# A change to a kernel

A Trainium2 kernel in Tile for eight cores. Each change is traced through the code before it is run; then its result is given, and at the end why.

## The inputs

From the reference program:

~~~python
kernel_name = 'mk_flamingo_gated_d1_seqx_r4_7b7fe6'
~~~

The reference program's inputs, by name, type and shape, before any split over the cores:

~~~text
x: bfloat16 [2, 1024, 256]
ctx_768: bfloat16 [2, 154, 192]
g_xattn: bfloat16 [1]
g_ffn: bfloat16 [1]
L0_xattn_Wq: bfloat16 [256, 1024]
L0_xattn_Wk: bfloat16 [192, 1024]
L0_xattn_Wv: bfloat16 [192, 1024]
L0_xattn_Wo: bfloat16 [1024, 256]
L0_xattn_bo: bfloat16 [256]
L0_ffn_ln_gamma: bfloat16 [256]
L0_ffn_ln_beta: bfloat16 [256]
L0_ffn_router_w: bfloat16 [8, 256]
L0_ffn_gate_up_w: bfloat16 [8, 1024, 256]
L0_ffn_down_w: bfloat16 [8, 256, 512]
~~~

## The kernel

This version passes the check below.

~~~python
import math
from concourse import dve_ops, mybir
from concourse.masks import make_identity, make_upper_triangular
AF = mybir.ActivationFunctionType
ALU = mybir.AluOpType
AX = mybir.AxisListType
BF = mybir.dt.bfloat16
F32 = mybir.dt.float32
I32 = mybir.dt.int32
ET = mybir.EngineType
GROUPS = [list(range(8))]
CORES = ("core_a", "core_b", "hbm")
def input_shard_spec():
    return {
        "x": ("core_a", ("core_b", "hbm"), None),
        "ctx_768": ("core_a", None, None),
        "L0_ffn_gate_up_w": (None, CORES, None),
        "L0_ffn_down_w": (None, CORES, None),
    }
def kernel(tc, ins, outs):
    nc = tc.nc
    out = outs[0]
    pe, act, dve, pool = nc.tensor, nc.scalar, nc.vector, nc.gpsimd
    with tc.sbuf_pool(name="sb", bufs=1) as sb, tc.sbuf_pool(name="wk", bufs=2) as wk, \
            tc.psum_pool(name="ps", bufs=1) as ps:
        def bank(dt=F32):
            return ps.tile([128, 512 if dt == F32 else 1024], dt, name="ps_a", tag="a", bufs=7)
        def half(dt=F32):
            return ps.tile([128, 256 if dt == F32 else 512], dt, name="ps_h", tag="a", bufs=7)
        x_sb = sb.tile([128, 2, 256], BF, name="x_sb")
        c_sb = sb.tile([77, 2, 192], BF, name="c_sb")
        wq = sb.tile([128, 2, 1024], BF, name="wq")
        wkk = sb.tile([96, 2, 1024], BF, name="wkk")
        wv = sb.tile([96, 2, 1024], BF, name="wv")
        wo = sb.tile([128, 8, 256], BF, name="wo")
        wg = sb.tile([128, 8, 256], BF, name="wg")
        wd = sb.tile([128, 2, 512], BF, name="wd")
        rw = sb.tile([8, 256], BF, name="rw")
        bob = sb.tile([128, 256], BF, name="bob")
        gab = sb.tile([128, 256], BF, name="gab")
        beb = sb.tile([128, 256], BF, name="beb")
        gg = sb.tile([128, 2], BF, name="gg")
        def row(name, n):
            return ins[name][:].rearrange("(o d) -> o d", o=1).to_broadcast([128, n])
        nc.sync.dma_start(out=x_sb[:], in_=ins["x"][0].rearrange("(t p) d -> p t d", p=128))
        nc.scalar.dma_start(out=c_sb[:], in_=ins["ctx_768"][0].rearrange("(c p) d -> p c d", p=77))
        nc.sync.dma_start(out=wkk[:], in_=ins["L0_xattn_Wk"][:, :].rearrange("(c p) d -> p c d", p=96))
        nc.scalar.dma_start(out=wq[:], in_=ins["L0_xattn_Wq"][:, :].rearrange("(c p) d -> p c d", p=128))
        nc.sync.dma_start(out=wg[:], in_=ins["L0_ffn_gate_up_w"][:, :, :].rearrange("e f d -> f e d"))
        nc.scalar.dma_start(out=wv[:], in_=ins["L0_xattn_Wv"][:, :].rearrange("(c p) d -> p c d", p=96))
        nc.sync.dma_start(out=wd[:], in_=ins["L0_ffn_down_w"][:, :, :].rearrange("(b e) d f -> (e d) b f", b=2))
        nc.sync.dma_start(out=wo[:], in_=ins["L0_xattn_Wo"][:, :].rearrange("(c p) d -> p c d", p=128))
        nc.sync.dma_start(out=gg[:, 0:1], in_=row("g_xattn", 1))
        nc.sync.dma_start(out=gg[:, 1:2], in_=row("g_ffn", 1))
        nc.sync.dma_start(out=bob[:], in_=row("L0_xattn_bo", 256))
        nc.sync.dma_start(out=rw[:], in_=ins["L0_ffn_router_w"][:, :])
        nc.sync.dma_start(out=gab[:], in_=row("L0_ffn_ln_gamma", 256))
        nc.sync.dma_start(out=beb[:], in_=row("L0_ffn_ln_beta", 256))
        every = [sb.tile([128, 8, 2, 384], BF, name=f"every{q}") for q in range(4)]
        sent = [sb.tile([128, 2, 384], BF, name=f"sent{q}") for q in range(4)]
        gat = [sb.tile([128, 8, 256], BF, name=f"gat{t}") for t in range(2)]
        of = out[:, :, :].rearrange("b (r t p) d -> t p (b r) d", r=4, t=2, p=128)
        cm = tc.collective(replica_groups=GROUPS, sems=6,
                           shared_outs=[e[:] for e in every] + [g[:] for g in gat])
        with cm as cc, tc.manual_schedule(engines={ET.PE, ET.Activation, ET.DVE, ET.Pool}):
            warm = sb.tile([128, 512], BF, name="warm")
            dve.memset(warm[:], 0.0)
            wact = sb.tile([128, 1], F32, name="wact")
            act.activation(wact[:], warm[:, 0:1], AF.Exp)
            ident = sb.tile([128, 128], BF, name="ident")
            make_identity(nc, ident[:])
            mhalf = sb.tile([128, 2], F32, name="mhalf")
            dve.memset(mhalf[:], -0.5)
            ctxT = sb.tile([96, 2, 160], BF, name="ctxT")
            dve.memset(ctxT[:, :, 154:160], 0.0)
            kT = sb.tile([128, 8, 160], BF, name="kT")
            dve.memset(kT[:, :, 154:160], 0.0)
            vA = sb.tile([128, 16, 65], BF, name="vA")
            dve.memset(vA[:, :, 64:65], 1.0)
            vR = sb.tile([128, 4, 65], BF, name="vR")
            dve.memset(vR[:, :, 64:65], 0.0)
            for j in range(4):
                dve.memset(vR[32 * j:32 * j + 26, :, 64:65], 1.0)
            onec = sb.tile([128, 1], BF, name="onec")
            dve.memset(onec[:], 1.0)
            fourc = sb.tile([128, 1], BF, name="fourc")
            dve.memset(fourc[:], 4.0)
            top2 = sb.tile([128, 2, 8], F32, name="top2")
            dve.memset(top2[:], 3e38)
            def busy(n):
                wm = bank()
                for i in range(n):
                    pe.matmul(wm[:], warm[:, 0:128], warm[:], start=True, stop=True)
            busy(6)
            st = sb.tile([128, 2, 6], F32, name="st0")
            mv = sb.tile([128, 2, 2], F32, name="mv0")
            for t in range(2):
                dve.bn_stats(out=st[:, t, :], in_=x_sb[:, t, :])
            for t in range(2):
                dve.bn_aggr(out=mv[:, t, :], in_=st[:, t, :])
            ve = sb.tile([128, 2], F32, name="ve0")
            dve.tensor_scalar(out=ve[:], in0=mv[:, :, 1], scalar1=1e-5, scalar2=None, op0=ALU.add)
            rs = sb.tile([128, 2], F32, name="rs0")
            pool.tensor_tensor(out=rs[:], in0=ve[:], in1=mhalf[:], op=ALU.pow)
            tp = half(BF)
            for c in range(2):
                for k in range(2):
                    pe.transpose(tp[0:96, k * 256 + c * 78:k * 256 + c * 78 + 77],
                                 c_sb[:, c, k * 96:(k + 1) * 96], ident[0:77, 0:77])
            for c in range(2):
                dve.tensor_copy(
                    out=ctxT[:, :, c * 77:c * 77 + 77],
                    in_=tp[0:96, 0:512].rearrange("p (k n) -> p k n", k=2)[:, :, c * 78:c * 78 + 77])
            busy(1)
            upper = sb.tile([128, 128], BF, name="upper")
            make_upper_triangular(nc, upper[:], val=1.0, diag=True)
            iota_f = sb.tile([128, 128], BF, name="iota_f")
            iota_i = sb.tile([128, 128], I32, name="iota_i")
            pool.iota(iota_i[:], pattern=[[1, 128]], base=1, channel_multiplier=0)
            pool.tensor_copy(out=iota_f[:], in_=iota_i[:])
            iota_p = sb.tile([128, 1], F32, name="iota_p")
            iota_j = sb.tile([128, 1], I32, name="iota_j")
            pool.iota(iota_j[:], pattern=[[1, 1]], base=1, channel_multiplier=1)
            pool.tensor_copy(out=iota_p[:], in_=iota_j[:])
            NH = 3
            xe_sb, hd_sb = [], []
            for i in range(NH):
                xe_sb.append(sb.tile([128, 2, 128], BF, name=f"xe{i}"))
                hd_sb.append(sb.tile([128, 128, 4], BF, name=f"hd{i}"))
                pool.memset(hd_sb[i][:], 0.0)
            def project_k(g):
                p_ = bank()
                n = min(3, 8 - 3 * g)
                for i in range(n):
                    p = 3 * g + i
                    for k in range(2):
                        pe.matmul(p_[:, i * 154:(i + 1) * 154], wkk[:, k, p * 128:(p + 1) * 128],
                                  ctxT[:, k, 0:154], start=(k == 0), stop=(k == 1))
                act.activation(kT[:, 3 * g:3 * g + n, 0:154],
                               p_[:, 0:n * 154].rearrange("p (a n) -> p a n", a=n), AF.Copy)
            xnT = sb.tile([128, 2, 256], BF, name="xnT")
            xn = sb.tile([128, 2, 256], BF, name="xn")
            qT = sb.tile([128, 8, 256], BF, name="qT")
            def project_q(t, g, on_act):
                ts = slice(t * 128, (t + 1) * 128)
                p_ = bank()
                for i in range(4):
                    p = 4 * g + i
                    for k in range(2):
                        pe.matmul(p_[:, i * 128:(i + 1) * 128], wq[:, k, p * 128:(p + 1) * 128],
                                  xnT[:, k, ts], start=(k == 0), stop=(k == 1))
                dst, src = qT[:, 4 * g:4 * g + 4, ts], p_[:].rearrange("p (a n) -> p a n", a=4)
                if on_act:
                    act.activation(dst, src, AF.Copy, scale=0.125)
                else:
                    dve.tensor_scalar(out=dst, in0=src, scalar1=0.125, scalar2=None, op0=ALU.mult)
            def project_v(hf):
                p_ = bank()
                for k in range(2):
                    pe.matmul(p_[:], ctxT[:, k, 0:128], wv[:, k, hf * 512:(hf + 1) * 512],
                              start=(k == 0), stop=(k == 1))
                dve.tensor_copy(out=vA[:, hf * 8:hf * 8 + 8, 0:64], in_=p_[:].rearrange("p (h c) -> p h c", h=8))
            def project_rest():
                p_ = bank()
                for hf in range(2):
                    for j in range(4):
                        c0 = hf * 512 + j * 128
                        for k in range(2):
                            pe.matmul(p_[32 * j:32 * j + 32, hf * 128:hf * 128 + 128], ctxT[:, k, 128:160],
                                      wv[:, k, c0:c0 + 128], start=(k == 0), stop=(k == 1))
                dve.tensor_copy(out=vR[:, :, 0:64], in_=p_[:, 0:256].rearrange("p (a c) -> p a c", a=4))
            def flip_gate_up(q, on_act):
                tp = half(BF)
                for i in range(2):
                    for k in range(2):
                        pe.transpose(tp[:, (2 * i + k) * 128:(2 * i + k + 1) * 128],
                                     wg[:, 2 * q + i, k * 128:(k + 1) * 128], ident[:])
                dst, src = sent[q][:, :, 0:256], tp[:, 0:512].rearrange("p (e n) -> p e n", e=2)
                if on_act:
                    act.activation(dst, src, AF.Copy)
                else:
                    dve.tensor_copy(out=dst, in_=src)
            def flip_down(b, on_act):
                tp = half(BF)
                for j in range(4):
                    pe.transpose(tp[:, j * 128:(j + 1) * 128], wd[:, b, j * 128:(j + 1) * 128], ident[:])
                tv = tp[:, 0:512].rearrange("p (j e d) -> p e j d", j=4, e=4)
                for q in range(2):
                    dst = sent[2 * b + q][:, :, 256:384].rearrange("p e (j d) -> p e j d", j=4)
                    if on_act:
                        act.activation(dst, tv[:, 2 * q:2 * q + 2], AF.Copy)
                    else:
                        dve.tensor_copy(out=dst, in_=tv[:, 2 * q:2 * q + 2])
            def send_weights(q):
                n = cc.remote_dma_broadcast_einops(every[q][:], sent[q][:], remote_sem=cc.sems[q],
                                                   repeat="R p e f -> S p R e f")
                cc.wait_inc(cc.sems[q], n, acquire=[every[q][:]])
            PTs = [sb.tile([128, 2, 2, 4, 128], BF, name=f"PT{t}") for t in range(2)]
            PRs = [sb.tile([128, 2, 2, 128], BF, name=f"PR{t}") for t in range(2)]
            def scores_rest(t):
                ts = slice(t * 128, (t + 1) * 128)
                R = [bank() for _ in range(2)]
                for p in range(8):
                    j, g2 = p % 4, p // 4
                    for s in range(2):
                        pe.matmul(R[s][32 * j:32 * j + 32, g2 * 128:(g2 + 1) * 128],
                                  kT[64 * s:64 * s + 64, p, 128:160], qT[64 * s:64 * s + 64, p, ts],
                                  start=True, stop=True)
                for s in range(2):
                    act.activation(PRs[t][:, s].rearrange("p a n -> p (a n)"), R[s][:, 0:256], AF.Exp)
            def scores(t, g2):
                ts = slice(t * 128, (t + 1) * 128)
                S = [bank() for _ in range(2)]
                for i in range(4):
                    p = 4 * g2 + i
                    for s in range(2):
                        pe.matmul(S[s][:, i * 128:(i + 1) * 128], kT[64 * s:64 * s + 64, p, 0:128],
                                  qT[64 * s:64 * s + 64, p, ts], start=True, stop=True)
                for s in range(2):
                    act.activation(PTs[t][:, g2, s].rearrange("p a n -> p (a n)"), S[s][:], AF.Exp)
            tg = sb.tile([128, 2], F32, name="tg")
            rT = sb.tile([128, 2, 8], BF, name="rT")
            xb = sb.tile([128, 2, 256], F32, name="xb")
            lb = sb.tile([128, 8], F32, name="lb")
            beT = sb.tile([128, 256], BF, name="beT")
            def small_vectors():
                tp = half(BF)
                for k in range(2):
                    pe.transpose(tp[:, k * 16:k * 16 + 8], rw[:, k * 128:(k + 1) * 128], ident[0:8, 0:8])
                tpv = tp[:, 0:32].rearrange("p (k n) -> p k n", k=2)
                dve.tensor_copy(out=rT[:], in_=tpv[:, :, 0:8])
                tp = half(BF)
                for k in range(2):
                    pe.transpose(tp[:, k * 128:(k + 1) * 128], beb[:, k * 128:(k + 1) * 128], ident[:])
                act.activation(beT[:], tp[:, 0:256], AF.Copy)
            def router_bias():
                B = half()
                for k in range(2):
                    pe.matmul(B[:, 0:8], beT[:, k * 128:(k + 1) * 128], rT[:, k, :], start=(k == 0), stop=(k == 1))
                act.activation(lb[:], B[:, 0:8], AF.Copy)
            bt = sb.tile([128, 256], F32, name="bt")
            def add_bias():
                pool.tensor_scalar(out=bt[:], in0=bob[:], scalar1=tg[:, 0:1], scalar2=None, op0=ALU.mult)
                for t in range(2):
                    pool.tensor_tensor(out=xb[:, t, :], in0=bt[:], in1=x_sb[:, t, :], op=ALU.add)
            x1s = [sb.tile([128, 256], F32, name=f"x1_{t}") for t in range(2)]
            ons = [sb.tile([128, 16, 64], BF, name=f"on{t}") for t in range(2)]
            oTs = [sb.tile([128, 8, 128], BF, name=f"oT{t}") for t in range(2)]
            rcs = sb.tile([128, 2, 16], F32, name="rcs")
            def attend(t):
                on, oT, rc = ons[t], oTs[t], rcs[:, t]
                onf = on[:].rearrange("p h c -> p (h c)")
                on5 = on[:].rearrange("p (g j s) c -> p g j s c", g=2, j=4)
                for j in range(4):
                    O = bank()
                    for i in range(4):
                        g, s = divmod(i, 2)
                        pe.matmul(O[:, i * 65:i * 65 + 65], PTs[t][:, g, s, j, :], vA[:, 8 * g + 2 * j + s, :],
                                  start=(i == 0), stop=False, skip_group_check=True)
                    for i in range(4):
                        g, s = divmod(i, 2)
                        pe.matmul(O[:, i * 65:i * 65 + 65], PRs[t][32 * j:32 * j + 32, s, g, :],
                                  vR[32 * j:32 * j + 32, i, :], start=False, stop=(i == 3), skip_group_check=True)
                    yield
                    Ov = O[:, 0:260].rearrange("p (g s c) -> p g s c", g=2, s=2)
                    dve.reciprocal(out=rc[:, 4 * j:4 * j + 4].rearrange("p (g s) -> p g s", g=2), in_=Ov[:, :, :, 64])
                    if t == 1 and j % 2 == 0:
                        for i in range(4):
                            act.activation(on5[:, i // 2, j, i % 2], O[:, i * 65:i * 65 + 64], AF.Copy,
                                           scale=rc[:, 4 * j + i:4 * j + i + 1])
                        yield
                        continue
                    dve.tensor_tensor(out=on5[:, :, j], in0=Ov[:, :, :, 0:64],
                                      in1=rc[:, 4 * j:4 * j + 4].rearrange("p (g s) -> p g s", g=2)[:, :, :, None]
                                      .to_broadcast([128, 2, 2, 64]), op=ALU.mult)
                    yield
                for hf in range(2):
                    tp = half(BF)
                    for c in range(4):
                        c4 = 4 * hf + c
                        pe.transpose(tp[:, c * 128:(c + 1) * 128], onf[:, c4 * 128:(c4 + 1) * 128], ident[:])
                    if t == 1 and hf == 0:
                        act.activation(oT[:, 4 * hf:4 * hf + 4].rearrange("p a n -> p (a n)"), tp[:, 0:512], AF.Copy)
                    else:
                        dve.tensor_copy(out=oT[:, 4 * hf:4 * hf + 4].rearrange("p a n -> p (a n)"), in_=tp[:, 0:512])
                    yield
            xf = sb.tile([128, 2, 256], BF, name="xf")
            xg = sb.tile([128, 2, 256], BF, name="xg")
            xgT = sb.tile([128, 2, 256], BF, name="xgT")
            xz = sb.tile([128, 2, 256], F32, name="xz")
            st1 = sb.tile([128, 2, 6], F32, name="st1")
            mv1 = sb.tile([128, 2, 2], F32, name="mv1")
            ve1 = sb.tile([128, 2, 2], F32, name="ve1")
            rr = sb.tile([128, 2, 2], F32, name="rr")
            lc = sb.tile([128, 2, 8], F32, name="lc")
            top = sb.tile([128, 2, 8], F32, name="top")
            nm = sb.tile([128, 2], F32, name="nm")
            ex = sb.tile([128, 2, 8], F32, name="ex")
            sm = sb.tile([128, 2], F32, name="sm")
            rest = sb.tile([128, 2, 8], F32, name="rest")
            mask = sb.tile([128, 2, 8], BF, name="mask")
            pos = sb.tile([128, 2, 8], F32, name="pos")
            posb = sb.tile([128, 2, 8], BF, name="posb")
            pr = sb.tile([128, 2, 8], F32, name="pr")
            cnt = sb.tile([1, 24], I32, name="cnt")
            ST = sb.tile([128, 2, 8, 128], BF, name="ST")
            flat = "p t e -> p (t e)"
            def logits(t, do, f32_bank=None, b16_bank=None):
                W = half() if f32_bank is None else f32_bank
                for c in range(8):
                    do(pe, lambda: pe.matmul(W[:, 0:256], oTs[t][:, c, :], wo[:, c, :], start=(c == 0), stop=(c == 7)))
                yield
                x1 = x1s[t]
                do(dve, lambda: dve.scalar_tensor_tensor(out=x1[:], in0=W[:, 0:256], scalar=tg[:, 0:1],
                                                         in1=xb[:, t, :], op0=ALU.mult, op1=ALU.add))
                do(dve, lambda: dve.bn_stats(out=st1[:, t], in_=x1[:]))
                do(dve, lambda: dve.bn_aggr(out=mv1[:, t], in_=st1[:, t]))
                do(dve, lambda: dve.scalar_tensor_tensor(out=xg[:, t], in0=x1[:], scalar=mv1[:, t, 0:1], in1=gab[:],
                                                         op0=ALU.subtract, op1=ALU.mult))
                do(dve, lambda: dve.tensor_scalar(out=ve1[:, t, 0:1], in0=mv1[:, t, 1:2], scalar1=1e-5, scalar2=None,
                                                  op0=ALU.add))
                do(dve, lambda: dve.tensor_scalar(out=ve1[:, t, 1:2], in0=mv1[:, t, 1:2], scalar1=1.0 + 1e-5,
                                                  scalar2=1e-10, op0=ALU.mult, op1=ALU.add))
                do(pool, lambda: pool.tensor_tensor(out=rr[:, t], in0=ve1[:, t], in1=mhalf[:], op=ALU.pow))
                yield
                tp = half(BF) if b16_bank is None else b16_bank
                for k in range(2):
                    do(pe, lambda: pe.transpose(tp[:, k * 128:(k + 1) * 128], xg[:, t, k * 128:(k + 1) * 128], ident[:]))
                yield
                do(dve, lambda: dve.tensor_copy(out=xgT[:, t], in_=tp[:, 0:256]))
                yield
                L = half() if f32_bank is None else f32_bank
                for k in range(2):
                    do(pe, lambda: pe.matmul(L[:, 0:8], xgT[:, t, k * 128:(k + 1) * 128], rT[:, k, :], start=(k == 0),
                                             stop=(k == 1)))
                yield
                do(dve, lambda: dve.scalar_tensor_tensor(out=lc[:, t], in0=L[:, 0:8], scalar=rr[:, t, 1:2], in1=lb[:],
                                                         op0=ALU.mult, op1=ALU.add))
                yield
            flags = [sb.tile([1, 1], I32, name=f"flag{t}") for t in range(2)]
            def check_range(t):
                cl = wk.tile([128, 16], F32, name="cl")
                gd = wk.tile([128, 16], BF, name="gd")
                dve.tensor_scalar(out=cl[:], in0=rcs[:, t], scalar1=1e-30, scalar2=1e20, op0=ALU.max, op1=ALU.min)
                yield
                dve.tensor_tensor(out=gd[:], in0=cl[:], in1=rcs[:, t], op=ALU.is_equal)
                yield
                F = half()
                pe.matmul(F[0:1, 0:16], onec[:], gd[:], start=True, stop=True)
                yield
                dve.tensor_reduce(out=flags[t][:], in_=F[0:1, 0:16], axis=AX.X, op=ALU.min)
                yield
            sP = sb.tile([128, 2, 160], BF, name="sP")
            sT = sb.tile([128, 2, 256], BF, name="sT")
            sm3 = sb.tile([128, 6], F32, name="sm3")
            def attend_less_max(t):
                order = tc.alloc_semaphore(f"order{t}")
                slow = ps.tile([128, 512], F32, name="ps_y", tag="y", bufs=1)
                slow_b = ps.tile([128, 1024], BF, name="ps_yb", tag="a", bufs=7)
                done, last = [0], [None]
                def then(eng, ins_of):
                    if last[0] is not None and last[0][0] is not eng or eng is not pe:
                        if last[0] is not None:
                            last[0][1].then_inc(order, 1)
                            done[0] += 1
                            eng.wait_ge(order, done[0])
                    last[0] = (eng, ins_of())
                with tc.tile_critical(name=f"slow{t}"):
                    for p in range(8):
                        ts, j = slice(t * 128, (t + 1) * 128), p % 4
                        rows = slice(32 * j, 32 * j + 26)
                        for s in range(2):
                            then(pe, lambda: pe.matmul(slow[:, s * 154:s * 154 + 154], qT[64 * s:64 * s + 64, p, ts],
                                                       kT[64 * s:64 * s + 64, p, 0:154], start=True, stop=True))
                        then(dve, lambda: dve.tensor_reduce(out=sm3[:, 0:2], axis=AX.X, op=ALU.max,
                                                            in_=slow[:, 0:308].rearrange("p (s k) -> p s k", s=2)))
                        then(dve, lambda: dve.tensor_scalar(out=sm3[:, 2:4], in0=sm3[:, 0:2], scalar1=-1.0,
                                                            scalar2=None, op0=ALU.mult))
                        for s in range(2):
                            then(act, lambda: act.activation(sP[:, s, 0:154], slow[:, s * 154:s * 154 + 154], AF.Exp,
                                                             bias=sm3[:, 2 + s:3 + s]))
                        for s in range(2):
                            then(pe, lambda: pe.transpose(slow_b[:, s * 128:s * 128 + 128], sP[:, s, 0:128], ident[:]))
                            then(pe, lambda: pe.transpose(slow_b[rows, 256 + s * 128:384 + s * 128], sP[:, s, 128:154],
                                                          ident[:]))
                        then(dve, lambda: dve.tensor_copy(out=sT[:, 0, :], in_=slow_b[:, 0:256]))
                        then(dve, lambda: dve.tensor_copy(out=sT[rows, 1, :], in_=slow_b[rows, 256:512]))
                        for s in range(2):
                            o = slow[:, 320 + 65 * s:385 + 65 * s]
                            then(pe, lambda: pe.matmul(o, sT[:, 0, s * 128:s * 128 + 128], vA[:, 2 * p + s, :],
                                                       start=True, stop=False))
                            then(pe, lambda: pe.matmul(o, sT[rows, 1, s * 128:s * 128 + 128],
                                                       vR[rows, p // 4 * 2 + s, :], start=False, stop=True))
                        ov = slow[:, 320:450].rearrange("p (s c) -> p s c", s=2)
                        then(dve, lambda: dve.reciprocal(out=sm3[:, 4:6], in_=ov[:, :, 64]))
                        then(dve, lambda: dve.tensor_tensor(
                            out=ons[t][:, 2 * p:2 * p + 2, :], in0=ov[:, :, 0:64],
                            in1=sm3[:, 4:6][:, :, None].to_broadcast([128, 2, 64]), op=ALU.mult))
                    onf = ons[t][:].rearrange("p h c -> p (h c)")
                    for c in range(8):
                        then(pe, lambda: pe.transpose(slow_b[:, c * 128:c * 128 + 128], onf[:, c * 128:c * 128 + 128],
                                                      ident[:]))
                    then(dve, lambda: dve.tensor_copy(out=oTs[t][:].rearrange("p a n -> p (a n)"), in_=slow_b[:]))
                    for _ in logits(t, then, slow, slow_b):
                        pass
            def fall_back(t):
                good = nc.values_load(flags[t][0:1, 0:1], min_val=0, max_val=128,
                                      skip_runtime_bounds_check_because="a count of at most 128 tokens")
                with tc.If(good < 128):
                    attend_less_max(t)
            def choose():
                lcf = lc[:].rearrange(flat)
                dve.tensor_scalar(out=lcf, in0=lcf, scalar1=10000.0, scalar2=-10000.0, op0=ALU.min, op1=ALU.max)
                for t in range(2):
                    dve.max(out=top[:, t], in_=lc[:, t])
                dve.tensor_copy(out=top2[:, :, 0:2], in_=top[:, :, 0:2])
                dve.tensor_scalar(out=nm[:], in0=top[:, :, 0], scalar1=-1.0, scalar2=None, op0=ALU.mult)
                for t in range(2):
                    dve.match_replace(out=rest[:, t], in_to_replace=top2[:, t], in_values=lc[:, t], imm_value=-1e30)
                dve.tensor_scalar(out=mask[:].rearrange(flat), in0=rest[:].rearrange(flat), scalar1=-1e20, scalar2=None,
                                  op0=ALU.is_lt)
                for t in range(2):
                    act.activation(ex[:, t], lc[:, t], AF.Exp, bias=nm[:, t:t + 1], accum_out=sm[:, t:t + 1])
                C = half()
                for t in range(2):
                    pe.matmul(C[0:1, 0:8], onec[:], mask[:, t], start=(t == 0), stop=(t == 1))
                for t in range(2):
                    pe.matmul(C[0:1, 8:16], fourc[:], mask[:, t], start=(t == 0), stop=(t == 1))
                pe.matmul(C[:, 16:24], upper[:], mask[:, 0], start=True, stop=True)
                pe.matmul(C[:, 24:32], upper[:], mask[:, 1], start=True, stop=False)
                pe.matmul(C[:, 24:32], onec[:].to_broadcast([128, 128]), mask[:, 0], start=False, stop=True)
                dve.tensor_scalar(out=cnt[:, 0:8], in0=C[0:1, 0:8], scalar1=1.0, scalar2=128.0, op0=ALU.max, op1=ALU.min)
                dve.tensor_scalar(out=cnt[:, 8:16], in0=C[0:1, 8:16], scalar1=4.0, scalar2=512.0, op0=ALU.max, op1=ALU.min)
                dve.tensor_tensor(out=pos[:].rearrange(flat), in0=C[:, 16:32], in1=mask[:].rearrange(flat), op=ALU.mult)
                yield
                dve.tensor_scalar(out=sm[:], in0=sm[:], scalar1=1e-8, scalar2=None, op0=ALU.add)
                dve.tensor_copy(out=posb[:].rearrange(flat), in_=pos[:].rearrange(flat))
                dve.reciprocal(out=sm[:], in_=sm[:])
                dve.tensor_tensor(out=pr[:], in0=ex[:], in1=sm[:][:, :, None].to_broadcast([128, 2, 8]), op=ALU.mult)
                dve.tensor_scalar(out=pr[:].rearrange(flat), in0=pr[:].rearrange(flat), scalar1=1e-8, scalar2=1.0,
                                  op0=ALU.max, op1=ALU.min)
                yield
            def inverse(t):
                G = bank(BF)
                for e in range(8):
                    pe.transpose(G[:, e * 128:e * 128 + 128], posb[:, t, e:e + 1].to_broadcast([128, 128]), ident[:])
                yield
                for hb in range(2):
                    dve.tensor_scalar(out=ST[:, t, hb * 4:hb * 4 + 4, :].rearrange("p e n -> p (e n)"),
                                      in0=G[:, hb * 512:hb * 512 + 512], scalar1=iota_p[:], scalar2=None,
                                      op0=ALU.is_equal)
                    yield
            def full_norm(t):
                xs = wk.tile([128, 256], F32, name="xs")
                pool.tensor_scalar(out=xs[:], in0=xg[:, t], scalar1=rr[:, t, 1:2], scalar2=None, op0=ALU.mult)
                pool.tensor_tensor(out=xf[:, t], in0=xs[:], in1=beb[:], op=ALU.add)
            def skip_path(t):
                rz = wk.tile([128, 1], F32, name="rz")
                dve.tensor_scalar(out=rz[:], in0=rr[:, t, 0:1], scalar1=tg[:, 1:2], scalar2=None, op0=ALU.mult)
                tz = wk.tile([128, 256], F32, name="tz")
                dve.tensor_scalar(out=tz[:], in0=x1s[t][:], scalar1=mv1[:, t, 0:1], scalar2=rz[:],
                                  op0=ALU.subtract, op1=ALU.mult)
                pool.tensor_tensor(out=xz[:, t], in0=tz[:], in1=x1s[t][:], op=ALU.add)
            regs = {}
            kr = {(en, v): eng.to_reg(v) for en, eng, vs in
                  ((ET.PE, pe, (1, 4)), (ET.Activation, act, (1, 2, 4, 128)), (ET.DVE, dve, (1,))) for v in vs}
            def extents():
                for en, eng, c0, dims in (
                        (ET.PE, pe, 0, (((1, 0),), ((4, 0),))),
                        (ET.Activation, act, 0, (((1, 0), (128, 2)), ((1, 4), (4, 0)))),
                        (ET.DVE, dve, 8, (((1, 0),),))):
                    def shape(n):
                        return [(kr[en, st], kr[en, num] if num else n) for st, num in dim] + \
                            [(kr[en, 1], kr[en, 1])] * (4 - len(dim))
                    _, n = nc.values_load_multi_w_load_instructions(
                        cnt[0:1, c0:c0 + 8], [en], min_val=1, max_val=512,
                        skip_runtime_bounds_check_because="a count clamped to 1 ... 128 slots")
                    for k, dim in enumerate(dims):
                        srs = [eng.shape_register(8 * k + e) for e in range(8)]
                        for q in range(2):
                            eng.move_shape(srs[4 * q:4 * q + 4], [shape(n[e]) for e in range(4 * q, 4 * q + 4)])
                        regs[en, k] = srs
            Ps, ys = {}, {}
            def place(e):
                Ps[e] = P = wk.tile([128, 2, 128], BF, name="P", bufs=4)
                for t in range(2):
                    dve.tensor_scalar(out=P[:, t], in0=iota_f[:], scalar1=pos[:, t, e:e + 1], scalar2=pr[:, t, e:e + 1],
                                      op0=ALU.is_equal, op1=ALU.mult)
            def dispatch(e):
                rp, ra = regs[ET.PE, 0][e], regs[ET.Activation, 0][e]
                X = half()
                Xv = X[:].rearrange("p (k n) -> p k n", k=2)
                for k in range(2):
                    for t in range(2):
                        pe.matmul(Xv[:, k, :].shape_from_register(rp), xf[:, t, k * 128:(k + 1) * 128],
                                  Ps[e][:, t].shape_from_register(rp), start=(t == 0), stop=(t == 1),
                                  skip_group_check=True)
                act.activation(xe_sb[e % NH][:].shape_from_register(ra), Xv.shape_from_register(ra), AF.Copy)
            def gate_up(e):
                ev, o = every[e // 2], e % 2
                rp, rp4 = regs[ET.PE, 0][e], regs[ET.PE, 1][e]
                ra, rd = regs[ET.Activation, 1][e], regs[ET.DVE, 0][e]
                xe, hd = xe_sb[e % NH], hd_sb[e % NH]
                GU = [bank() for _ in range(2)]
                GUv = [g[:].rearrange("p (n j) -> p n j", j=4) for g in GU]
                sl = wk.tile([128, 128, 4], BF, name="sl", bufs=3)
                for g in range(2):
                    for j in range(4):
                        for k in range(2):
                            pe.matmul(GUv[g][:, :, j].shape_from_register(rp4),
                                      ev[:, 4 * g + j, o, k * 128:(k + 1) * 128],
                                      xe[:, k, :].shape_from_register(rp), start=(k == 0), stop=(k == 1),
                                      skip_group_check=True)
                    if g == 0:
                        act.activation(sl[:].shape_from_register(ra), GUv[0].shape_from_register(ra), AF.Silu)
                dve.custom_op(dve_ops.TENSOR_MUL_SAT, out=hd[:].rearrange("p n j -> p (n j)").shape_from_register(rd),
                              in0=GU[1][:].shape_from_register(rd),
                              in1=sl[:].rearrange("p n j -> p (n j)").shape_from_register(rd), s0=3.3e38, s1=-3.3e38)
            def down(e):
                ev, o = every[e // 2], e % 2
                y = half()
                for j in range(4):
                    pe.matmul(y[:], hd_sb[e % NH][:, :, j], ev[:, :, o, 256 + j * 32:288 + j * 32],
                              start=(j == 0), stop=(j == 3))
                ys[e] = wk.tile([128, 256], BF, name="ys", bufs=3)
                act.activation(ys[e][:], y[:], AF.Copy)
            def combine(e):
                if e == 0:
                    ys["Y"] = ps.tile([128, 512], F32, name="ps_y", tag="y", bufs=1)
                Y = ys["Y"]
                for t in range(2):
                    pe.matmul(Y[:, t * 256:t * 256 + 256], ST[:, t, e, :], ys[e][:], start=(e == 0 and t == 0),
                              stop=(e == 7), skip_group_check=True)
            def finish(t):
                rt = sb.tile([128, 256], BF, name=f"res{t}")
                dve.scalar_tensor_tensor(out=rt[:], in0=ys["Y"][:, t * 256:t * 256 + 256], scalar=tg[:, 1:2],
                                         in1=xz[:, t], op0=ALU.mult, op1=ALU.add)
                n = cc.remote_dma_broadcast_einops(gat[t][:], rt[:], remote_sem=cc.sems[4 + t],
                                                   repeat="R p f -> S p R f")
                cc.wait_inc(cc.sems[4 + t], n, acquire=[gat[t][:]])
                (nc.sync, nc.scalar)[t].dma_start(out=of[t], in_=gat[t][:])
            for t in range(2):
                dve.tensor_scalar(out=xn[:, t, :], in0=x_sb[:, t, :], scalar1=mv[:, t, 0:1], scalar2=rs[:, t:t + 1],
                                  op0=ALU.subtract, op1=ALU.mult)
            project_k(0)
            project_k(1)
            tp = half(BF)
            for t in range(2):
                for k in range(2):
                    pe.transpose(tp[:, (2 * k + t) * 128:(2 * k + t + 1) * 128], xn[:, t, k * 128:(k + 1) * 128], ident[:])
            dve.tensor_copy(out=xnT[:].rearrange("p k n -> p (k n)"), in_=tp[:])
            project_k(2)
            busy(2)
            project_q(0, 0, True)
            project_q(0, 1, True)
            flip_gate_up(0, False)
            flip_gate_up(1, False)
            busy(1)
            scores_rest(0)
            scores(0, 0)
            project_v(0)
            flip_down(0, False)
            send_weights(0)
            send_weights(1)
            project_v(1)
            scores(0, 1)
            project_rest()
            project_q(1, 0, True)
            act.activation(tg[:], gg[:], AF.Tanh)
            project_q(1, 1, False)
            a0, a1 = attend(0), attend(1)
            def now(eng, ins_of):
                return ins_of()
            g0, g1 = logits(0, now), logits(1, now)
            k0, k1, ch = check_range(0), check_range(1), choose()
            def go(g, n=1):
                for _ in range(n):
                    next(g, None)
            go(a0, 3)
            add_bias()
            scores_rest(1)
            scores(1, 0)
            go(a0, 4)
            scores(1, 1)
            go(a0, 2)
            small_vectors()
            go(a0)
            go(k0, 2)
            go(a1)
            go(g0)
            go(a1, 2)
            go(k0)
            go(g0)
            go(k0)
            flip_gate_up(2, True)
            flip_down(1, True)
            send_weights(2)
            go(a1, 2)
            router_bias()
            go(g0)
            go(a1, 2)
            go(g0, 2)
            go(a1)
            go(g0)
            full_norm(0)
            go(a1, 2)
            go(k1, 2)
            fall_back(0)
            flip_gate_up(3, True)
            send_weights(3)
            go(g1)
            go(k1)
            go(g1)
            go(k1)
            go(g1, 4)
            fall_back(1)
            full_norm(1)
            go(ch)
            act.activation(wact[:], warm[:, 0:1], AF.Silu)
            extents()
            go(ch)
            i0, i1 = inverse(0), inverse(1)
            place(0)
            go(i0)
            go(i1)
            dispatch(0)
            place(1)
            dispatch(1)
            go(i0)
            gate_up(0)
            place(2)
            go(i1)
            dispatch(2)
            go(i0)
            gate_up(1)
            go(i1)
            for e in range(8):
                if e + 3 < 8:
                    place(e + 3)
                if e + 2 < 8:
                    gate_up(e + 2)
                if e + 3 < 8:
                    dispatch(e + 3)
                down(e)
                if e:
                    combine(e - 1)
                if e == 2:
                    skip_path(0)
                    skip_path(1)
            combine(7)
            finish(0)
            finish(1)
~~~

## The check

Each version is built for the chip and then run in the instruction-level simulator with its race detector on. The run must end, and the outputs must be finite and agree with the reference within bounds. A version can fail by a data race, a semaphore race, a deadlock, NaN or inf, wrong values, a read of memory that it has not written, or a refusal by the build. The simulator fills memory that was never written with NaN and refuses most reads of bytes that still belong to an earlier tile. Tile gives a tile its slot at its first write; tiles of one tag take their slots in the order in which the code first writes them, while other ready work may be reordered; a deadlock over slots is found when the kernel is built.

## Change 1, to the kernel above

~~~diff
--- before.py
+++ after.py
@@ -292,6 +292,7 @@
             mv1 = sb.tile([128, 2, 2], F32, name="mv1")
             ve1 = sb.tile([128, 2, 2], F32, name="ve1")
             rr = sb.tile([128, 2, 2], F32, name="rr")
+            su = sb.tile([128, 2], F32, name="su")
             lc = sb.tile([128, 2, 8], F32, name="lc")
             top = sb.tile([128, 2, 8], F32, name="top")
             nm = sb.tile([128, 2], F32, name="nm")
@@ -305,37 +306,37 @@
             cnt = sb.tile([1, 24], I32, name="cnt")
             ST = sb.tile([128, 2, 8, 128], BF, name="ST")
             flat = "p t e -> p (t e)"
-            def logits(t, do, f32_bank=None, b16_bank=None):
-                W = half() if f32_bank is None else f32_bank
+            Ws = {}
+            def project_out(t, do):
                 for c in range(8):
-                    do(pe, lambda: pe.matmul(W[:, 0:256], oTs[t][:, c, :], wo[:, c, :], start=(c == 0), stop=(c == 7)))
-                yield
+                    do(pe, lambda: pe.matmul(Ws[t][:, 0:256], oTs[t][:, c, :], wo[:, c, :], start=(c == 0), stop=(c == 7)))
+            def logits(t):
+                W = Ws[t]
                 x1 = x1s[t]
-                do(dve, lambda: dve.scalar_tensor_tensor(out=x1[:], in0=W[:, 0:256], scalar=tg[:, 0:1],
-                                                         in1=xb[:, t, :], op0=ALU.mult, op1=ALU.add))
-                do(dve, lambda: dve.bn_stats(out=st1[:, t], in_=x1[:]))
-                do(dve, lambda: dve.bn_aggr(out=mv1[:, t], in_=st1[:, t]))
-                do(dve, lambda: dve.scalar_tensor_tensor(out=xg[:, t], in0=x1[:], scalar=mv1[:, t, 0:1], in1=gab[:],
-                                                         op0=ALU.subtract, op1=ALU.mult))
-                do(dve, lambda: dve.tensor_scalar(out=ve1[:, t, 0:1], in0=mv1[:, t, 1:2], scalar1=1e-5, scalar2=None,
-                                                  op0=ALU.add))
-                do(dve, lambda: dve.tensor_scalar(out=ve1[:, t, 1:2], in0=mv1[:, t, 1:2], scalar1=1.0 + 1e-5,
-                                                  scalar2=1e-10, op0=ALU.mult, op1=ALU.add))
-                do(pool, lambda: pool.tensor_tensor(out=rr[:, t], in0=ve1[:, t], in1=mhalf[:], op=ALU.pow))
-                yield
-                tp = half(BF) if b16_bank is None else b16_bank
-                for k in range(2):
-                    do(pe, lambda: pe.transpose(tp[:, k * 128:(k + 1) * 128], xg[:, t, k * 128:(k + 1) * 128], ident[:]))
-                yield
-                do(dve, lambda: dve.tensor_copy(out=xgT[:, t], in_=tp[:, 0:256]))
-                yield
-                L = half() if f32_bank is None else f32_bank
-                for k in range(2):
-                    do(pe, lambda: pe.matmul(L[:, 0:8], xgT[:, t, k * 128:(k + 1) * 128], rT[:, k, :], start=(k == 0),
-                                             stop=(k == 1)))
-                yield
-                do(dve, lambda: dve.scalar_tensor_tensor(out=lc[:, t], in0=L[:, 0:8], scalar=rr[:, t, 1:2], in1=lb[:],
-                                                         op0=ALU.mult, op1=ALU.add))
+                dve.scalar_tensor_tensor(out=x1[:], in0=W[:, 0:256], scalar=tg[:, 0:1], in1=xb[:, t, :],
+                                         op0=ALU.mult, op1=ALU.add, accum_out=su[:, t:t + 1])
+                dve.tensor_scalar(out=su[:, t:t + 1], in0=su[:, t:t + 1], scalar1=1.0 / 256, scalar2=None, op0=ALU.mult)
+                dve.scalar_tensor_tensor(out=xg[:, t], in0=x1[:], scalar=su[:, t:t + 1], in1=gab[:],
+                                         op0=ALU.subtract, op1=ALU.mult)
+                dve.bn_stats(out=st1[:, t], in_=x1[:])
+                yield
+                tp = half(BF)
+                for k in range(2):
+                    pe.transpose(tp[:, k * 128:(k + 1) * 128], xg[:, t, k * 128:(k + 1) * 128], ident[:])
+                yield
+                dve.bn_aggr(out=mv1[:, t], in_=st1[:, t])
+                dve.tensor_copy(out=xgT[:, t], in_=tp[:, 0:256])
+                dve.tensor_scalar(out=ve1[:, t, 0:1], in0=mv1[:, t, 1:2], scalar1=1e-5, scalar2=None, op0=ALU.add)
+                dve.tensor_scalar(out=ve1[:, t, 1:2], in0=mv1[:, t, 1:2], scalar1=1.0 + 1e-5, scalar2=1e-10,
+                                  op0=ALU.mult, op1=ALU.add)
+                pool.tensor_tensor(out=rr[:, t], in0=ve1[:, t], in1=mhalf[:], op=ALU.pow)
+                yield
+                L = half()
+                for k in range(2):
+                    pe.matmul(L[:, 0:8], xgT[:, t, k * 128:(k + 1) * 128], rT[:, k, :], start=(k == 0), stop=(k == 1))
+                yield
+                dve.scalar_tensor_tensor(out=lc[:, t], in0=L[:, 0:8], scalar=rr[:, t, 1:2], in1=lb[:],
+                                         op0=ALU.mult, op1=ALU.add)
                 yield
             flags = [sb.tile([1, 1], I32, name=f"flag{t}") for t in range(2)]
             def check_range(t):
@@ -401,13 +402,13 @@
                         then(pe, lambda: pe.transpose(slow_b[:, c * 128:c * 128 + 128], onf[:, c * 128:c * 128 + 128],
                                                       ident[:]))
                     then(dve, lambda: dve.tensor_copy(out=oTs[t][:].rearrange("p a n -> p (a n)"), in_=slow_b[:]))
-                    for _ in logits(t, then, slow, slow_b):
-                        pass
+                    project_out(t, then)
             def fall_back(t):
                 good = nc.values_load(flags[t][0:1, 0:1], min_val=0, max_val=128,
                                       skip_runtime_bounds_check_because="a count of at most 128 tokens")
                 with tc.If(good < 128):
                     attend_less_max(t)
+            Cs = {}
             def choose():
                 lcf = lc[:].rearrange(flat)
                 dve.tensor_scalar(out=lcf, in0=lcf, scalar1=10000.0, scalar2=-10000.0, op0=ALU.min, op1=ALU.max)
@@ -421,6 +422,7 @@
                                   op0=ALU.is_lt)
                 for t in range(2):
                     act.activation(ex[:, t], lc[:, t], AF.Exp, bias=nm[:, t:t + 1], accum_out=sm[:, t:t + 1])
+                yield
                 C = half()
                 for t in range(2):
                     pe.matmul(C[0:1, 0:8], onec[:], mask[:, t], start=(t == 0), stop=(t == 1))
@@ -429,10 +431,10 @@
                 pe.matmul(C[:, 16:24], upper[:], mask[:, 0], start=True, stop=True)
                 pe.matmul(C[:, 24:32], upper[:], mask[:, 1], start=True, stop=False)
                 pe.matmul(C[:, 24:32], onec[:].to_broadcast([128, 128]), mask[:, 0], start=False, stop=True)
+                yield
                 dve.tensor_scalar(out=cnt[:, 0:8], in0=C[0:1, 0:8], scalar1=1.0, scalar2=128.0, op0=ALU.max, op1=ALU.min)
                 dve.tensor_scalar(out=cnt[:, 8:16], in0=C[0:1, 8:16], scalar1=4.0, scalar2=512.0, op0=ALU.max, op1=ALU.min)
                 dve.tensor_tensor(out=pos[:].rearrange(flat), in0=C[:, 16:32], in1=mask[:].rearrange(flat), op=ALU.mult)
-                yield
                 dve.tensor_scalar(out=sm[:], in0=sm[:], scalar1=1e-8, scalar2=None, op0=ALU.add)
                 dve.tensor_copy(out=posb[:].rearrange(flat), in_=pos[:].rearrange(flat))
                 dve.reciprocal(out=sm[:], in_=sm[:])
@@ -458,17 +460,19 @@
                 rz = wk.tile([128, 1], F32, name="rz")
                 dve.tensor_scalar(out=rz[:], in0=rr[:, t, 0:1], scalar1=tg[:, 1:2], scalar2=None, op0=ALU.mult)
                 tz = wk.tile([128, 256], F32, name="tz")
-                dve.tensor_scalar(out=tz[:], in0=x1s[t][:], scalar1=mv1[:, t, 0:1], scalar2=rz[:],
+                dve.tensor_scalar(out=tz[:], in0=x1s[t][:], scalar1=su[:, t:t + 1], scalar2=rz[:],
                                   op0=ALU.subtract, op1=ALU.mult)
                 pool.tensor_tensor(out=xz[:, t], in0=tz[:], in1=x1s[t][:], op=ALU.add)
             regs = {}
             kr = {(en, v): eng.to_reg(v) for en, eng, vs in
                   ((ET.PE, pe, (1, 4)), (ET.Activation, act, (1, 2, 4, 128)), (ET.DVE, dve, (1,))) for v in vs}
-            def extents():
+            def extents(*of):
                 for en, eng, c0, dims in (
                         (ET.PE, pe, 0, (((1, 0),), ((4, 0),))),
                         (ET.Activation, act, 0, (((1, 0), (128, 2)), ((1, 4), (4, 0)))),
                         (ET.DVE, dve, 8, (((1, 0),),))):
+                    if en not in of:
+                        continue
                     def shape(n):
                         return [(kr[en, st], kr[en, num] if num else n) for st, num in dim] + \
                             [(kr[en, 1], kr[en, 1])] * (4 - len(dim))
@@ -571,60 +575,64 @@
             a0, a1 = attend(0), attend(1)
             def now(eng, ins_of):
                 return ins_of()
-            g0, g1 = logits(0, now), logits(1, now)
+            g0, g1 = logits(0), logits(1)
             k0, k1, ch = check_range(0), check_range(1), choose()
             def go(g, n=1):
                 for _ in range(n):
                     next(g, None)
+            def attended(t):
+                Ws[t] = half()
+                project_out(t, now)
+                fall_back(t)
             go(a0, 3)
             add_bias()
             scores_rest(1)
             scores(1, 0)
             go(a0, 4)
             scores(1, 1)
-            go(a0, 2)
-            small_vectors()
             go(a0)
             go(k0, 2)
+            go(a0)
+            go(k0, 2)
+            go(a0)
+            small_vectors()
             go(a1)
+            attended(0)
+            go(a1, 2)
             go(g0)
-            go(a1, 2)
-            go(k0)
-            go(g0)
-            go(k0)
             flip_gate_up(2, True)
             flip_down(1, True)
             send_weights(2)
             go(a1, 2)
             router_bias()
+            go(g0, 2)
+            go(a1, 2)
             go(g0)
-            go(a1, 2)
-            go(g0, 2)
             go(a1)
+            go(k1, 2)
             go(g0)
             full_norm(0)
-            go(a1, 2)
+            go(a1)
             go(k1, 2)
-            fall_back(0)
+            go(a1)
             flip_gate_up(3, True)
             send_weights(3)
+            attended(1)
+            busy(2)
+            go(g1, 4)
+            busy(3)
             go(g1)
-            go(k1)
-            go(g1)
-            go(k1)
-            go(g1, 4)
-            fall_back(1)
             full_norm(1)
             go(ch)
+            busy(2)
+            go(ch, 2)
             act.activation(wact[:], warm[:, 0:1], AF.Silu)
-            extents()
-            go(ch)
+            extents(ET.Activation, ET.PE)
             i0, i1 = inverse(0), inverse(1)
             place(0)
-            go(i0)
-            go(i1)
             dispatch(0)
             place(1)
+            extents(ET.DVE)
             dispatch(1)
             go(i0)
             gate_up(0)
@@ -633,6 +641,8 @@
             dispatch(2)
             go(i0)
             gate_up(1)
+            go(i1)
+            go(i0)
             go(i1)
             for e in range(8):
                 if e + 3 < 8:
~~~

### Trace

1. The diff, hunk by hunk.
 - Adds `su`, [128,2] F32 in `sb`, 8 bytes per partition.
 - `logits` is split: `project_out(t, do)` writes `Ws[t][:, 0:256]`; `logits(t)` reads it, gets the mean from `accum_out=su`, and runs `bn_aggr`, `ve1` and `rr` one step later. It now has five yields.
 - The slow path ends in `project_out(t, then)`, not in all of `logits`.
 - `choose` gains yields before and after the `C` matmuls and loses the one after `pos`.
 - `skip_path` reads `su` for `mv1[..., 0:1]`. `extents(*of)` filters by engine.
 - The drive order changes: `attended(t)` does projection then `fall_back(t)`; `k0`, `k1`, `small_vectors`, `inverse`, `extents(ET.DVE)` move; four more `busy` calls on tag "a".

2. `accum_out` operands. `in0` is PSUM, `scalar` and `in1` are SBUF, so there is one tensor input from PSUM, which VectorE may take. The output is `x1`, F32 in SBUF, and `su` is F32, so no narrow accumulation. The running value is the row sum of x1. Is `su` read before it is written? The accumulator output writes `su[:, t:t+1]`, then `tensor_scalar` by 1/256 rewrites it, then `xg` subtracts it. The Trainium skill's VectorE page warns that a [P,1] statistic used as the next op's scalar is stale without a semaphore. These are tile accesses outside a critical section, where the framework generates the waits. The value is mean(x1) over 256 columns, equal to the former `mv1[...,0:1]` up to fp32 rounding.

3. Variance. `bn_stats` follows `xg` in step one; `bn_aggr` writes `mv1[:, t]` in step three, before both `ve1` writes, and `rr` follows on Pool. Its readers are the `lc` op (step five), `full_norm(t)` after step five, and `skip_path` at e == 2. Each is later in the text and on a tracked tile.

4. Generator counts, attend(0). It yields 4×2+2 = 10. Calls: 3, 4, 1, 1, 1 = 10. After 3: j=0 done and j=1 matmuls. After 7: j=2 done and j=3 matmuls. The 8th runs the j=3 reciprocal, writing `rcs[:, 0, 12:16]`. Only then does `go(k0, 2)` read `rcs[:, 0]`, all 16 columns. The next `go(k0, 2)` runs the `F` matmul and the reduce into `flags[0]`. The 9th and 10th fill `oT[0:4]` and `oT[4:8]`, before `attended(0)`.

5. attend(1): 1+2+2+2+1+1+1 = 10. The 8th is the j=3 reciprocal, ahead of the first `go(k1, 2)`; the second pair comes before `attended(1)`, and the 10th call fills the last of `oTs[1]` before it. So both flags and both `oTs` are written in time.

6. logits: g0 is driven 1+2+1+1 = 5, g1 4+1 = 5. `W = Ws[t]` is evaluated at the first `next`, after `attended(t)` set the key. `rT` comes from `small_vectors`, before `attended(0)`; `lb` from `router_bias`, before g0's fifth step. `xb` comes from `add_bias`. Nothing is left unwritten.

7. Fallback handshake. In the branch, `then` puts each PE instruction behind the last DVE or ACT one. The last DVE instruction before the projection is the copy of `slow_b` into `oTs[t]`. The first projection matmul sees a different engine in `last`, so the copy gets `then_inc(order, 1)`, `done` goes up by one and PE waits on that value. Matmuls c=1..7 follow on PE with no wait; the tensor page states matmuls start and complete in program order. Can anything in the block read `Ws[t]` unordered? No: its DVE read is now outside the branch and the framework orders it behind both possible writers. Does the branch's rewrite accumulate on the earlier projection? c=0 has `start=True`, clearing the bits, so it overwrites.
 The DVE write of `oTs[t]` in the branch against the earlier projection's reads is a tracked dependency that the critical section takes on. Overflowed attention no longer reaches `x1`: the branch rewrites W first.

8. Slots of tag "a" (7 banks; "y" holds the eighth). Does a held tile block a later one? Writes before the first branch: hf0 tp, F, hf1 tp, two tps of `small_vectors`, O (a1, j=0), Ws[0], then `slow_b`. `slow_b` is the eighth from hf0 tp, whose copy is earlier in the text. Open across the branch are O and Ws[0], two slots of seven. Their readers come in `go(a1, 2)` and `go(g0)`. Between Ws[0] and its read only `slow_b` and O(j=1) are written: no cycle.
 Before the second branch: L, hf0 tp, F, hf1 tp, the gate-up tp, Ws[1]; only Ws[1] is open. `busy(2)` adds one bank with no reader, released after its matmuls.

9. choose: `go(ch)` gives top, mask and ex; `go(ch, 2)` gives the `C` matmuls, then cnt, pos, posb, sm and pr. Nothing outside `choose` reads `cnt` before `extents(ET.Activation, ET.PE)`, or `pos` and `pr` before `place(0)`. The yield after `C` is crossed inside the same `go(ch, 2)`, so no tile is allocated between write and read there. The matmul flags in `C` are in the same sequence.

10. Registers. `*of` is a local tuple that hides the output view only inside `extents`; `finish` still sees the outer `of`. `dispatch(0)` needs (PE,0) and (Activation,0), both loaded. The first use of (DVE,0) is `gate_up(0)`, after `extents(ET.DVE)`. That load reads `cnt[0:1, 8:16]`, written in choose.

11. inverse: three steps each. i0: before `gate_up(0)`, before `gate_up(1)`, and after it. i1: after `place(2)`, then twice after `gate_up(1)`. All of `ST` is written before `combine(0)` at e=1. Slots: X0, X1, G0, GU, GU, G1, X2 fill seven; gate_up(1) takes two that the ACT copies of X0 and X1 have freed. gate_up(2) may need G0, whose last reader, i0's third step, stands earlier in DVE's order and waits only on earlier PE work. The middle trips hold no G, so the loop has its former pressure.

12. Weighing. The riskiest new access is `Ws[t]`, written on both paths and read after the branch; `start=(c == 0)`, the `then` wait and the position of `go(g0)` after `attended(0)` close it. Second is `accum_out`, whose F32 operands are legal by the rules stated, though the printed lines do not show the builder's own handling of it on this instruction. No count, slot or first read fails. The forecast is a pass.

Verdict before the run: it passes the check (chance of passing: 85 in 100).

### Result

The version passed the check.

## Why change 1 passed

A near version read memory that it had not written, or went out of bounds:

~~~text
concourse.bass_interp.WorkerFailure: Worker process crashed during simulation: 2 (exit code 1), 3 (exit code 1), 4 (exit code 1), 6 (exit code 1), 7 (exit code 1), 8 (exit code 1)
Worker 2 raised RuntimeError: Attempt to read data for sbuf tensor rcs_241 (id: 74) accessed memory that's partially uninitialized
(The other workers' errors are in this exception's `raised`, and on stderr.)
~~~

From that version to this one:

~~~diff
--- before.py
+++ after.py
@@ -609,6 +609,6 @@
             go(a1, 2)
             go(g0)
+            go(a1)
             go(k1, 2)
-            go(a1)
             go(g0)
             full_norm(0)
~~~

The easiest place to break is the hoisted range check of token tile 1. `check_range(1)` begins with one instruction that reads all 16 columns, `in0=rcs[:, t]`, while `attend(1)` writes `rcs` four columns at a time, `rc[:, 4 * j:4 * j + 4]`, at its 2nd, 4th, 6th and 8th calls. Columns 12 to 15 therefore exist only after the eighth call.

In this version the calls before the first `go(k1, 2)` are 1+2+2+2+1 = 8, the last being the single `go(a1)` directly above it. That line closes the risk. The near version has the same lines with that `go(a1)` below the check: only seven calls come first, so the `j=3` reciprocal stands after the read in the program. Its message, `rcs_241` "partially uninitialized", fits. The message names no columns; by the count they are 12 to 15 of tile 1, since `check_range(0)` has the eighth `a0` call first in both.

The deciding rule comes from the code and the message: the framework orders a read behind writes already issued and cannot order it behind one written later in the text. The kernel before the change ran all ten `a1` calls before `go(k1, 2)`.

On a chip. No chip run of this version is shown, and a pass in the simulator leaves that open.

The trace in hindsight. The forecast was right. Step 5 decided it: the eighth `a1` call is the `j=3` reciprocal and comes "ahead of the first `go(k1, 2)`"; the recount 1+2+2+2+1 agrees. Step 12 nevertheless ranked `Ws[t]` and `accum_out` as the riskiest accesses, not this one.

Step 1 is false in "four more `busy` calls": the diff adds three, `busy(2)`, `busy(3)` and `busy(2)`. Its "one step later" is wrong too: `su` is written in the first step of `logits`, and `bn_aggr`, `ve1` and `rr` run in the third, two steps later, as step 3 itself says.

Step 12 left open how the builder treats `accum_out` on `scalar_tensor_tensor`, which no printed line shows; the pass settles that build and simulator accept it, with values inside the bounds.

To carry over. When a generator-driven check is moved up between the calls of the generator that fills its input, count the calls to the write of the last slice that the check reads, and confirm that call stands first in the text.
